# A change to a kernel

A Trainium2 kernel in raw Bass. Each change is traced through the code before it is run; then its result is given, and at the end why.

## The inputs

From the reference program:

~~~python
kernel_name = 'mk_vit_tower_cls_d1_tok_img512_r4_df463e'
~~~

The reference program's inputs, by name, type and shape:

~~~text
x: float32 [16, 1, 128, 128]
cls_tok: float32 [1, 1, 128]
L0_tok_W1_w: float32 [128, 256]
L0_tok_W1_b: float32 [128]
L0_tok_W1_sw: float32 [128, 256]
L0_tok_W1_sb: float32 [128]
L0_tok_W2_w: float32 [128, 256]
L0_tok_W2_b: float32 [128]
L0_tok_W2_sw: float32 [128, 256]
L0_tok_W2_sb: float32 [128]
L0_tok_W3_w: float32 [128, 128]
L0_tok_W3_b: float32 [128]
L0_tok_eps_in1: float32 [256]
L0_tok_eps_out1: float32 [128]
L0_tok_eps_in2: float32 [256]
L0_tok_eps_out2: float32 [128]
L0_attn_w_qkv: float32 [128, 384]
L0_attn_w_out: float32 [128, 128]
L0_attn_b_out: float32 [128]
L0_attn_norm_g: float32 [1, 8, 1, 1]
L0_attn_norm_b: float32 [1, 8, 1, 1]
L0_ffn_router_w: float32 [128, 8]
L0_ffn_w1: float32 [8, 128, 512]
L0_ffn_b1: float32 [8, 512]
L0_ffn_w2: float32 [8, 512, 128]
L0_ffn_b2: float32 [8, 128]
L0_ffn_gamma: float32 [8, 128]
L0_ffn_beta: float32 [8, 128]
~~~

## The kernel

This version passes the check below. Parts that the changes do not touch are left out, as marked.

~~~python
import math
from contextlib import ExitStack
import numpy as np
import concourse.bass as bass
from concourse import mybir
F32 = mybir.dt.float32
I32 = mybir.dt.int32
U32 = mybir.dt.uint32
ALU = mybir.AluOpType
ACT = mybir.ActivationFunctionType
AX = mybir.AxisListType
P = 128
IMAGES, SIDE, PATCH = 16, 128, 16
GRID = SIDE // PATCH
PATCHES = GRID * GRID
TOKENS = IMAGES * PATCHES
FEATURES = PATCH * PATCH
HALVES = FEATURES // P
TILES = TOKENS // P
CLS = TILES // 2
NT = TILES + 1
BANK = 512
CHUNKS = TOKENS // BANK
CT = TILES // CHUNKS
# ... lines 25 to 27 left out
GROUPS = 4
VW = 2 * HD + 2
GT = TILES // GROUPS
GI = IMAGES // GROUPS
EXPERTS, HIDDEN = 8, 512
FT = HIDDEN // P
CHUNK_AT = [0, CLS + 1]
ROUTED = [(0, CLS + 1), (CLS + 1, CLS + 1 + CT // 2), (CLS + 1 + CT // 2, NT)]
PARTS = len(ROUTED)
PART_AT, PART_T = [0, CLS + 1, CLS + 1 + CT // 2], [CT, CT // 2, CT // 2]
PATCH_TILE = [0, CT, CT + CT // 2]
PIECES = [(0, 2), (2, CLS + 1), (CLS + 1, CLS + 3), (CLS + 3, NT)]
PIECE_AT = [0, 2, CLS + 1, CLS + 3]
# ... lines 41 to 53 stand in the diff
BODY_COLS = [("w3T", P), ("b3", P), ("pos", P), ("ident", P), ("cls", P), ("wq", P), ("wk", P), ("wv", P),
             ("wout", P), ("bout", P), ("beta_rep", P), ("sel", NT), ("router", EXPERTS), ("mask", KEYS), ("inv_n", 1),
             ("par_scaled", 2), ("par", 2), ("g_tab", HP), ("b_tab", HP), ("b_col", 1)]
def columns(spec):
    at, found = 0, {}
    for name, width in spec:
        found[name] = (at, at + width)
        at += width
    return found, at
NOISE_AT, NOISE_W = columns(NOISE_COLS)
BODY_AT, BODY_W = columns(BODY_COLS)
def vit_tower(nc, patches, noise, body, b1, w1b1, w2, gb2, out):
    ctx = ExitStack()
    with ctx:
        def sb(name, shape, dtype=F32):
            return ctx.enter_context(nc.sbuf_tensor(name, shape, dtype))
        def sem(name):
            return ctx.enter_context(nc.semaphore(name))
        rows = nc.dram_tensor("rows", ((EXPERTS * SEG + 1) * P, ROW), F32, kind="Internal").ap()
        back = nc.dram_tensor("back", (P * K * NT, P), F32, kind="Internal").ap()
        pack = nc.dram_tensor("pack", (P, EXPERTS, PACK), F32, kind="Internal").ap()
# ... lines 75 to 88 left out
        D = sb("D", [P, GROUPS, HP, GI, PATCHES])
        SQ = sb("SQ", [P, GROUPS, HP, GI, PATCHES])
        SQ_flat = SQ[:, :, :, :, :].rearrange("p g h i k -> p (g h i k)")
        parts = SQ_flat
        g_sb = parts[:, 0 * TOKENS:1 * TOKENS]
        n_sb = parts[:, 1 * TOKENS:2 * TOKENS]
        e_sb = parts[:, 2 * TOKENS:3 * TOKENS]
        m_sb = parts[:, 3 * TOKENS:4 * TOKENS]
        pairs = sb("pairs", [P, BANK])
        inv_pair = sb("inv_pair", [P, BANK // 2])
        last_parts = sb("last_parts", [P, 4 * TOKENS])
        r_sb = last_parts[:, 0:TOKENS]
        gn_sb = last_parts[:, TOKENS:2 * TOKENS]
        gT = sb("gT", [P, TOKENS])
# ... lines 103 to 122 left out
        after = sb("after", [P, PATCHES])
# ... lines 124 to 131 left out
        mu = sb("mu", [P, GROUPS, GT * HP, 2])
        m2 = sb("m2", [P, GROUPS, GT * HP, 2])
        ss = sb("ss", [P, GROUPS, GT * HP, 2])
        sd = sb("sd", [P, GROUPS, GT * HP, 2])
        rs = sb("rs", [P, GROUPS, GT * HP, 2])
        rg = sb("rg", [P, GROUPS, GT * HP, 2])
        mg = sb("mg", [P, GROUPS, GT * HP, 2])
        cf = sb("cf", [P, GROUPS, GT * HP, 2])
        att_eps = sb("att_eps", [P, 1])
        normed = [sb(f"normed{b}", [P, GT * P]) for b in range(2)]
        shifted = [sb(f"shifted{b}", [P, GT * P]) for b in range(2)]
        mixed = [sb(f"mixed{b}", [P, GT, P]) for b in range(2)]
        oT = xT_oT[:, 0:TOKENS]
        acc = sb("acc", [P, NT, P])
        x2k = sb("x2k", [P, NT, K, ROW])
        x2 = x2k[:, :, 0, 0:P]
        x2T = last_parts[:, 2 * TOKENS:3 * TOKENS]
        x2T_cls = sb("x2T_cls", [P, 1])
        blank = sb("blank", [P, SEG, ROW])
# ... lines 151 to 157 stand in the diff
        beta_sel = sb("beta_sel", [P, NT, P])
        lg = sb("lg", [P, NT, EXPERTS])
        top = sb("top", [P, NT, 8])
        top_at = sb("top_at", [P, NT, 8], U32)
        top_atf = sb("top_atf", [P, NT, K])
        dlt = sb("dlt", [P, NT])
        ex = sb("ex", [P, NT])
        den = sb("den", [P, NT])
        hot = sb("hot", [P, K, NT, EXPERTS])
        chosen = [sb(f"chosen{c}", [P, EXPERTS, b - a]) for c, (a, b) in enumerate(ROUTED)]
        upto_tile = [sb(f"upto_tile{c}", [P, EXPERTS, b - a]) for c, (a, b) in enumerate(ROUTED)]
        place = sb("place", [P, NT, EXPERTS])
        hot_place = sb("hot_place", [P, K, NT, EXPERTS])
        place_k = sb("place_k", [P, K, NT])
        row_at = sb("row_at", [P, K, NT], U32)
        over = sb("over", [P, EXPERTS, NT])
# ... lines 174 to 183 stand in the diff
        gate = sb("gate", [P, NT, EXPERTS])
        gateT = sb("gateT", [P, P])
        moe_eps = sb("moe_eps", [P, 1])
        w2_all = sb("w2_all", [P, EXPERTS, FT, P])
# ... lines 188 to 194 stand in the diff
        LN2_TILES = [(CLS, CLS + 1)] + [(a, a + GT) for a in GROUP_AT]
        D_flat = D[:, :, :, :, :].rearrange("p g h i k -> p (g h i k)")
        packed = [(D_flat, last_parts)[b % 2][:, b // 2 * PACK:(b // 2 + 1) * PACK] for b in range(NW)]
        token_cols = SQ_flat[:, K * NT * P:(K + 1) * NT * P]
        picks = [x for x in (xT_oT[:, 0:NT * P], xn[:, :, :].rearrange("p t d -> p (t d)"), h[:, :, :].rearrange("p t d -> p (t d)"))]
        SUM_BANK = [0, 1, 4]
        back_sb = SQ_flat[:, 0:K * NT * P].rearrange("p (k t d) -> p k t d", k=K, d=P)
        xg = [sb(f"xg{b}", [P, ROW]) for b in range(SLOTS)]
        xgT = [sb(f"xgT{b}", [P, P]) for b in range(2)]
        hid = [sb(f"hid{b}", [P, FT, P]) for b in range(2)]
        xgb = [sb(f"xgb{b}", [P, P]) for b in range(3)]
        y = [sb(f"y{b}", [P, P]) for b in range(2)]
        u = [sb(f"u{b}", [P, P]) for b in range(2)]
        kTm_flat = kTm[:, :, :, :].rearrange("p i a r -> p (i a r)")
        z = [(kTm_flat, gT)[b // 16][:, b % 16 * P:(b % 16 + 1) * P] for b in range(SLOTS)]
# ... lines 210 to 232 left out
        gate_read, exp_done, mish_dve, gn_done, gT_done = (
            sem("gate_read"), sem("exp_done"), sem("mish_dve"), sem("gn_done"), sem("gT_done"))
# ... lines 235 to 243 left out
        scores_ps, D_done, squared, o_ps, sums_ps, vsum_ps = (
            sem("scores_ps"), sem("D_done"), sem("squared"), sem("o_ps"), sem("sums_ps"), sem("vsum_ps"))
# ... lines 246 to 256 left out
        count_steps, slots_done = sem("count_steps"), sem("slots_done")
# ... lines 258 to 261 left out
        packed_up, tables_set, upto_set = sem("packed_up"), sem("tables_set"), sem("upto_set")
        dispatched, cls_dispatched = sem("dispatched"), sem("cls_dispatched")
        xg_loaded = [sem(f"xg_loaded{b}") for b in range(ROW_SEMS + LOCAL)]
        pack_loaded = [sem(f"pack_loaded{b}") for b in range(NW)]
# ... lines 266 to 269 left out
            sem("u_done"), sem("z_done"))
        z_sent = sem("z_sent")
        token_cols_set, picked, picked_sums = sem("token_cols_set"), sem("picked"), sem("picked_sums")
        back_in, picks_added, first_added, both_added, stored = (
            [sem(f"back_in{n}") for n in range(len(PIECES))], sem("picks_added"), sem("first_added"), sem("both_added"), sem("stored"))
        bn1_done, bn2_done = sem("bn1_done"), sem("bn2_done")
        def noise_weights(x):
            return x.rearrange("p (s k n) -> p s k n", s=2, k=2)
        def store_stripe(queue, n, b):
            queue.dma_start(out[4 * n + b:4 * (n + 1):2, 1:KEYS, :].rearrange("t r d -> r t d"),
                            acc[PATCHES * b:PATCHES * (b + 1), PIECE_AT[n]:PIECE_AT[n] + 2, :]).then_inc(stored, 16)
        def row_sem(j):
# ... lines 282 to 287 stand in the diff
            if row_loads(j) > 1:
                queue.wait_ge(xg_loaded[row_sem(j)], 16)
            queue.dma_start(xg[j][:, :], rows.rearrange("(t p) d -> t p d", p=P)[bass.ds(tile_j, 1), :, :]
                            .rearrange("a p d -> (a p) d")).then_inc(xg_loaded[row_sem(j)], 16)
        def load_back(queue, n):
            a, b = PIECES[n]
            queue.wait_ge(z_sent, 16 * SENT)
            queue.dma_start(back_sb[:, :, a:b, :], back.rearrange("(p k t) d -> p k t d", k=K, t=NT)[:, :, a:b, :]
                            ).then_inc(back_in[n], 16)
        block = ctx.enter_context(nc.Block())
        @block.sync
        def _(sp):
            sp.dma_start(noise_sb[:, NF0:NOISE_W], noise[:, NF0:NOISE_W]).then_inc(factors_in, 16)
            for k in range(2):
                sp.dma_start(noise_weights(noise_sb[:, 0:NF0])[:, :, k, :], noise_weights(noise[:, 0:NF0])[:, :, k, :]).then_inc(noise_in[k], 16)
                sp.dma_start(xT[:, k, :, :], patches[:, k, :, :]).then_inc(patches_in[k], 16)
            sp.dma_start(body_sb[:, :], body).then_inc(body_in, 16)
            sp.dma_start(w2_all[:, :, :, :], w2).then_inc(w2_loaded, 16)
            sp.wait_ge(w2_loaded, 16)
            sp.wait_ge(blank_set, 2)
            for e in range(EXPERTS):
                sp.dma_start(rows[0:EXPERTS * SEG * P, :].rearrange("(e p r) d -> e p (r d)", e=EXPERTS, p=P)[e],
                             blank[:, :, :].rearrange("p r d -> p (r d)")).then_inc(rows_blank, 16)
            sp.dma_start(rows[EXPERTS * SEG * P:(EXPERTS * SEG + 1) * P, :], blank[:, 0, :]).then_inc(rows_blank, 16)
            sp.wait_ge(zeros_set, 1)
            sp.dma_start(back.rearrange("(p n) d -> p n d", p=P), zeros[:, :].unsqueeze(1).to_broadcast([P, K * NT, P])).then_inc(back_blank, 16)
            sp.dma_start(pack[:, :, 0:HIDDEN + FT], w1b1).then_inc(packed_up, 16)
# ... lines 315 to 320 stand in the diff
            sp.wait_ge(gate_set, 1)
            sp.wait_ge(x2_twice, 1)
            for k in range(K):
# ... lines 324 to 347 stand in the diff
                sp.wait_ge(both_added, n + 1)
                store_stripe(sp, n, 0)
                if n == 1:
                    sp.dma_start(out[:, 0:1, :].rearrange("t r d -> r t d"),
                                 acc[0:1, CLS:CLS + 1, :].to_broadcast([1, IMAGES, P])).then_inc(stored, 16)
            sp.wait_ge(stored, 16 * (2 * len(PIECES) + 1))
        @block.gpsimd
        def _(pool):
            nc.gpsimd.memset(e_base[:, :], math.e).then_inc(pow_const, 1)
            nc.gpsimd.iota(after_raw[:, :], [[1, PATCHES]], 0, -1, allow_small_or_imprecise_dtypes=True).then_inc(after_iota, 1)
            nc.gpsimd.iota(n_raw[:, :], [[0, 1]], 2, 1, allow_small_or_imprecise_dtypes=True).then_inc(after_iota, 1)
            nc.gpsimd.memset(vb[:, :, :, :], 0.0).then_inc(vb_zero, 1)
            nc.gpsimd.memset(blank[:, :, :], 0.0).then_inc(blank_set, 1)
            nc.gpsimd.iota(x2k[:, :, :, P].bitcast(U32), [[1, NT], [NT, K]], 0, K * NT).then_inc(tables_set, 1)
# ... lines 362 to 374 stand in the diff
            pool.wait_ge(blank_set, 1)
            nc.gpsimd.memset(blank[:, :, P:P + 1].bitcast(U32), SKIP).then_inc(blank_set, 1)
            pool.wait_ge(pow_const, 1)
            def dispatch(t, c):
                pool.wait_ge(row_at_done, c + 1)
                pool.wait_ge(gate_set, c + 1)
                pool.wait_ge(x2_twice, c + 1)
                for k in range(K):
                    nc.gpsimd.indirect_dma_start(
                        rows, bass.IndirectOffsetOnAxis(ap=row_at[:, k, t:t + 1], axis=0), x2k[:, t, k, :], None,
                        bounds_check=EXPERTS * SEG * P - 1, oob_is_err=False).then_inc(dispatched, 16)
            pool.wait_ge(rows_blank, 16 * (EXPERTS + 1))
            pool.wait_ge(tables_set, TABLES)
# ... lines 388 to 398 left out
            pool.wait_ge(sums_ps, GROUPS)
            nc.gpsimd.iota(token_cols, [[1, NT * P]], 0, 0, allow_small_or_imprecise_dtypes=True).then_inc(token_cols_set, 1)
            pool.wait_ge(back_blank, 16)
            def with_bias(j):
                pool.wait_ge(xg_loaded[row_sem(j)], 16 * row_loads(j))
                pool.wait_ge(pack_loaded[j % NW], 16 * (j // NW + 1))
                if j >= 3:
                    pool.wait_ge(y_done, j - 2)
                nc.gpsimd.tensor_tensor(xgb[j % 3][:, :], xg[j][:, 0:P], packed[j % NW][:, HIDDEN + FT + P:PACK],
                                        ALU.add).then_inc(xgb_done, 1)
            def send(j):
                pool.wait_ge(z_done, j + 1)
                nc.gpsimd.indirect_dma_start(
                    back, bass.IndirectOffsetOnAxis(ap=xg[j][:, P:P + 1].bitcast(U32), axis=0), z[j], None,
                    bounds_check=P * K * NT - 1, oob_is_err=False).then_inc(z_sent, 16)
            for j in range(SLOTS):
                with_bias(j)
                if 2 <= j < SENT + 2:
                    send(j - 2)
        @block.scalar
        def _(act):
# ... lines 420 to 454 left out
            act.wait_ge(tables_set, TABLES)
            nc.scalar.activation(v_rep[:, :], ones[:, :], ACT.Copy, scale=v_cls_b[:, 0:1]).then_inc(cls_done, 1)
            def copy_norm(c):
                act.wait_ge(xnT_ps, c + 2)
                act.wait_ge(neg_set, 1)
                nc.scalar.activation(xsT[:, 8 * c:8 * (c + 1), :, :],
                                     ps[:, XN_BANK[c], :].rearrange("p (i r) -> p i r", r=PATCHES).unsqueeze(2).to_broadcast([P, 8, 2, PATCHES]),
# ... lines 462 to 481 left out
            def square(g):
                act.wait_ge(D_done, g + 1)
                nc.scalar.activation(SQ[:, g, :, :, :], D[:, g, :, :, :], ACT.Square).then_inc(squared, 1)
# ... lines 485 to 535 left out
            copy_norm2(1)
            norm2_deviation(4)
            twice(1)
            nc.scalar.activation(table_scrap[:, 3:4], zeros[:, 0:1], ACT.Exp)
            exp_gates(1)
            copy_norm2(2)
            twice(2)
            act.wait_ge(body_in, 16)
            for t in range(NT):
                last = nc.scalar.activation(beta_sel[0:E1, t, :], bd("beta_rep", E1), ACT.Copy, scale=bd("sel", E1)[:, t:t + 1])
            last.then_inc(beta_sel_done, 1)
            exp_gates(2)
            nc.scalar.activation(table_scrap[:, 4:5], zeros[:, 0:1], ACT.Sqrt)
# ... lines 549 to 555 stand in the diff
                act.wait_ge(pack_loaded[j % NW], 16 * (j // NW + 1))
                if j >= 2:
                    act.wait_ge(y_ps, j - 1)
                for f in range(FT):
                    act.wait_ge(hid_ps, 2 * j + f // 2 + 1)
                    nc.scalar.activation(hid[j % 2][:, f, :], ps[:, 2 + 2 * (j % 2) + f // 2, f % 2 * P:(f % 2 + 1) * P], ACT.Relu,
                                         bias=packed[j % NW][:, HIDDEN + f:HIDDEN + f + 1]).then_inc(hid_done, 1)
            def deviation(j):
                act.wait_ge(y_var, j + 1)
                nc.scalar.activation(ysd[j % 2][:, :], ymv[j % 2][:, 1:2], ACT.Sqrt, bias=moe_eps[:, 0:1]).then_inc(y_sd, 1)
            def scaled(j):
                act.wait_ge(u_done, j + 1)
                nc.scalar.activation(z[j], u[j % 2][:, :], ACT.Copy, scale=yg[j % 2][:, 0:1]).then_inc(z_done, 1)
            for j in range(SLOTS + 2):
                if j >= 2:
                    deviation(j - 2)
                if j < SLOTS:
# ... lines 573 to 581 left out
        def _(dve):
# ... lines 583 to 590 left out
            nc.vector.scalar_tensor_tensor(out=f_abs[:, :], in0=raw, scalar=-1.0, in1=raw, op0=ALU.mult, op1=ALU.max
                                           ).then_inc(f_abs_done, 1)
            dve.wait_ge(f_parts, 2)
            nc.vector.tensor_tensor(f_noise[:, :], f_root[:, :], f_sign[:, :], ALU.mult).then_inc(f_done, 1)
            dve.wait_ge(f_done, 1)
            for k in range(2):
                dve.wait_ge(noise_in[k], 16)
                nc.vector.tensor_tensor(
                    sw_eo[:, 2 * k:2 * k + 2, :], nz("sw").rearrange("p (k n) -> p k n", n=P)[:, 2 * k:2 * k + 2, :],
                    fz("eo_row")[:, k * P:(k + 1) * P].unsqueeze(1).to_broadcast([P, 2, P]), ALU.mult
                ).then_inc(f_done, 1)
                dve.wait_ge(f_done, 2 + k)
                for half in range(2 * k, 2 * k + 2):
                    nc.vector.scalar_tensor_tensor(out=w_noisy[:, half, :], in0=sw_eo[:, half, :], scalar=fz("ei")[:, half:half + 1],
                                                   in1=nz("w")[:, half * P:(half + 1) * P], op0=ALU.mult, op1=ALU.add
                                                   ).then_inc(w_done, 1)
            nc.vector.tensor_tensor(b_noisy[:, :], nz("sb"), fz("eo_col"), ALU.mult).then_inc(f_done, 1)
            dve.wait_ge(f_done, 4)
            nc.vector.tensor_tensor(b_noisy[:, :], b_noisy[:, :], nz("b"), ALU.add).then_inc(b_done, 1)
# ... lines 610 to 612 left out
            for half in range(2):
                rows64 = slice(PATCHES * half, PATCHES * (half + 1))
                nc.vector.tensor_scalar(after[rows64, :], after_raw[rows64, :], float(-PATCHES * half), None, ALU.is_ge
                                        ).then_inc(after_set, 1)
                nc.vector.tensor_scalar(n_col[rows64, :], n_raw[rows64, :], float(-PATCHES * half), None, ALU.add
# ... lines 618 to 622 left out
            def stats(src, sem_done, n, tiles=LN_TILES):
                a, b = tiles[n]
# ... lines 625 to 630 left out
            def normalise(dst, src, sd_sem, rstd_sem, out_sem, n, tiles=LN_TILES):
                a, b = tiles[n]
# ... lines 633 to 635 left out
                for t in range(a, b):
                    nc.vector.tensor_scalar(dst[:, t, :], src[:, t, :], mv[:, t, 0:1], rstd[:, t:t + 1],
                                            ALU.subtract, ALU.mult).then_inc(out_sem, 1)
            Q = BANK // 4
            def recip_of(c):
                n, m, r = n_sb[:, c * BANK:(c + 1) * BANK], m_sb[:, c * BANK:(c + 1) * BANK], r_sb[:, c * BANK:(c + 1) * BANK]
                pair = pairs[:, :]
                nc.vector.scalar_tensor_tensor(out=pair[:, 0:2 * Q], in0=n[:, 0:2 * Q], scalar=2.0, in1=m[:, 2 * Q:4 * Q],
                                               op0=ALU.add, op1=ALU.mult).then_inc(recip_steps, 1)
                dve.wait_ge(recip_steps, 7 * c + 1)
                nc.vector.tensor_tensor(pair[:, 2 * Q:3 * Q], pair[:, 0:Q], pair[:, Q:2 * Q], ALU.mult).then_inc(recip_steps, 1)
# ... lines 647 to 649 left out
                nc.vector.tensor_tensor(inv_pair[:, 0:Q], pair[:, 3 * Q:4 * Q], pair[:, Q:2 * Q], ALU.mult
                                        ).then_inc(recip_steps, 1)
                nc.vector.tensor_tensor(inv_pair[:, Q:2 * Q], pair[:, 3 * Q:4 * Q], pair[:, 0:Q], ALU.mult
                                        ).then_inc(recip_steps, 1)
                dve.wait_ge(recip_steps, 7 * c + 5)
                nc.vector.tensor_tensor(r[:, 0:2 * Q], inv_pair[:, :], m[:, 2 * Q:4 * Q], ALU.mult
                                        ).then_inc(recip_steps, 1)
                nc.vector.scalar_tensor_tensor(out=r[:, 2 * Q:4 * Q], in0=n[:, 0:2 * Q], scalar=2.0, in1=inv_pair[:, :],
                                               op0=ALU.add, op1=ALU.mult).then_inc(recip_steps, 1)
                dve.wait_ge(recip_steps, 7 * c + 7)
            def mish_start(c):
# ... lines 661 to 665 left out
                nc.vector.scalar_tensor_tensor(out=n_sb[:, sl], in0=e_sb[:, sl], scalar=2.0, in1=e_sb[:, sl],
                                               op0=ALU.add, op1=ALU.mult).then_inc(mish_dve, 1)
                dve.wait_ge(mish_dve, 3 * c + 2)
                nc.vector.tensor_scalar(m_sb[:, last_half], n_sb[:, last_half], 2.0, None, ALU.add).then_inc(mish_dve, 1)
                dve.wait_ge(mish_dve, 3 * c + 3)
            def mish_end(c):
                sl = slice(c * BANK, (c + 1) * BANK)
                dve.wait_ge(gate_read, c + 1)
                nc.vector.tensor_tensor(gn_sb[:, sl], g_sb[:, sl], n_sb[:, sl], ALU.mult).then_inc(gn_done, 1)
                dve.wait_ge(gn_done, c + 1)
                nc.vector.tensor_tensor(gn_sb[:, sl], gn_sb[:, sl], r_sb[:, sl], ALU.mult).then_inc(gT_done, 1)
                dve.wait_ge(gT_done, 2 * c + 1)
                dve.wait_ge(inner_ps, c + 1)
                nc.vector.scalar_tensor_tensor(out=gT[:, sl], in0=ps[:, 2 * c + 1, :], scalar=b_noisy[:, 1:2],
                                               in1=gn_sb[:, sl], op0=ALU.add, op1=ALU.mult).then_inc(gT_done, 1)
            def embed(c):
                dve.wait_ge(h_ps, c + 1)
                nc.vector.tensor_tensor(h[:, CHUNK_AT[c]:CHUNK_AT[c] + CT, :],
                                        ps[:, 4 + c, :].rearrange("p (t d) -> p t d", d=P),
                                        posb[:, :].unsqueeze(1).to_broadcast([P, CT, P]), ALU.add).then_inc(h_done, 1)
                dve.wait_ge(h_done, c + 1)
                stats(h, (bn1_done, ln_stats), c + 1)
            def evict(g):
                dve.wait_ge(scores_ps, g + 1)
                dve.wait_ge(after_set, 8)
                nc.vector.tensor_tensor(
                    D[:, g, :, :, :], ps[:, 0:HP, 0:GI * PATCHES].rearrange("p h (i k) -> p h i k", k=PATCHES),
                    after[:, :].unsqueeze(1).unsqueeze(1).to_broadcast([P, HP, GI, PATCHES]), ALU.mult).then_inc(D_done, 1)
            def head_sums(g):
# ... lines 695 to 697 left out
                nc.vector.tensor_scalar(mu[:, g, :, :], sums, bd("inv_n"), None, ALU.mult).then_inc(head_steps, 1)
                dve.wait_ge(head_steps, 8 * g + 1)
                nc.vector.tensor_tensor(m2[:, g, :, :], mu[:, g, :, :], sums, ALU.mult).then_inc(head_steps, 1)
                dve.wait_ge(head_steps, 8 * g + 2)
                nc.vector.tensor_tensor(ss[:, g, :, :], squares, m2[:, g, :, :], ALU.subtract).then_inc(ss_done, 1)
            def mix(g):
                b = g % 2
                per_head = [gb_row[:, s, :].rearrange("p (h a) -> p h a", a=2).unsqueeze(1).to_broadcast([P, GT, HP, 2]) for s in range(2)]
# ... lines 706 to 710 left out
                nc.vector.tensor_tensor(tiles_of_heads(rg), tiles_of_heads(rs), per_head[0], ALU.mult).then_inc(head_steps, 1)
                dve.wait_ge(head_steps, 8 * g + 4)
                nc.vector.tensor_tensor(mg[:, g, :, :], mu[:, g, :, :], rg[:, g, :, :], ALU.mult).then_inc(head_steps, 1)
                nc.vector.tensor_tensor(
# ... lines 715 to 717 left out
                    rg[:, g, :, :].unsqueeze(3).to_broadcast([P, GT * HP, 2, HD]), ALU.mult).then_inc(head_steps, 1)
                dve.wait_ge(head_steps, 8 * g + 5)
                nc.vector.tensor_tensor(tiles_of_heads(cf), per_head[1], tiles_of_heads(mg), ALU.subtract).then_inc(head_steps, 1)
                dve.wait_ge(head_steps, 8 * g + 7)
                dve.wait_ge(vsum_ps, g + 1)
                nc.vector.tensor_tensor(
                    shifted[b][:, :].rearrange("p (n d) -> p n d", d=HD), ps[:, 6 + b, 0:GT * P].rearrange("p (n d) -> p n d", d=HD),
                    cf[:, g, :, :].rearrange("p n a -> p (n a)").unsqueeze(2).to_broadcast([P, GT * HEADS, HD]), ALU.mult
# ... lines 726 to 729 left out
                nc.vector.tensor_tensor(mixed[b][:, :, :], normed[b][:, :].rearrange("p (t d) -> p t d", d=P),
                                        shifted[b][:, :].rearrange("p (t d) -> p t d", d=P), ALU.add).then_inc(mixed_done, 1)
# ... lines 732 to 737 left out
            nc.vector.tensor_tensor(hb_cls[0:1, :], bd("cls", 1), bd("bout", 1), ALU.add).then_inc(consts_set, 1)
            heads = body_sb[:, BODY_AT["g_tab"][0]:BODY_AT["b_tab"][1]].rearrange("p (s h) -> p s h", s=2)
            for a in range(2):
                nc.vector.tensor_scalar(gb_tmp[:, :, :, a], heads, ident[:, PATCHES * a:PATCHES * a + 1], None, ALU.mult
                                        ).then_inc(head_set, 1)
            nc.vector.tensor_tensor(posb[:, :], bd("pos"), bd("b3"), ALU.add).then_inc(consts_set, 1)
# ... lines 744 to 752 left out
            nc.vector.tensor_tensor(acc[0:1, CLS, :], ps[0:1, 7, P:2 * P], hb_cls[0:1, :], ALU.add).then_inc(acc_done, 1)
            dve.wait_ge(after_set, 8)
            nc.vector.scalar_tensor_tensor(out=tab[:, :], in0=ps[:, 7, P:2 * P], scalar=n_col[:, 0:1], in1=bd("bout"),
                                           op0=ALU.mult, op1=ALU.add).then_inc(tab_set, 1)
# ... lines 757 to 763 left out
            def residual_sums(g):
                at = GROUP_AT[g]
                dve.wait_ge(proj_ps, g + 2)
                nc.vector.tensor_tensor(acc[:, at:at + GT, :], ps[:, 6 + g % 2, GT * P:2 * GT * P].rearrange("p (t d) -> p t d", d=P),
                                        h[:, at:at + GT, :], ALU.add).then_inc(acc_done, 1)
# ... lines 769 to 772 left out
            def choose(c):
# ... lines 774 to 776 left out
                dve.wait_ge(tables_set, TABLES)
# ... lines 778 to 780 left out
                if c == 0:
                    nc.vector.tensor_copy(lg[:, CLS, :], slot[:, 0:EXPERTS]).then_inc(lg_done, 1)
# ... lines 783 to 785 left out
                for t in range(a, b):
                    nc.vector.max(top[:, t, :], lg[:, t, :]).then_inc(topped, 1)
                dve.wait_ge(topped, b)
                nc.vector.tensor_tensor(dlt[:, a:b], top[:, a:b, 1], top[:, a:b, 0], ALU.subtract).then_inc(dlt_done, 1)
                for t in range(a, b):
                    nc.vector.max_index(top_at[:, t, :], top[:, t, :], lg[:, t, :]).then_inc(top_index, 1)
                dve.wait_ge(top_index, b)
                nc.vector.tensor_copy(top_atf[:, a:b, :], top_at[:, a:b, 0:K]).then_inc(top_cast, 1)
            def rank_tables(c):
# ... lines 795 to 797 left out
                for k in range(K):
                    nc.vector.tensor_tensor(hot[:, k, a:b, :], iota[:, a:b, :],
                                            top_atf[:, a:b, k:k + 1].to_broadcast([P, n, EXPERTS]), ALU.is_equal
                                            ).then_inc(hot_done, 1)
                dve.wait_ge(hot_done, [2, 5, 7][c])
                if c == 0:
                    nc.vector.tensor_scalar(hot[:, :, CLS, :], hot[:, :, CLS, :], ident[:, 0:1], None, ALU.mult).then_inc(hot_done, 1)
                    dve.wait_ge(hot_done, 3)
                nc.vector.tensor_tensor(chosen[c][:, :, :].rearrange("p e t -> p t e"), hot[:, 0, a:b, :], hot[:, 1, a:b, :], ALU.add
                                        ).then_inc(chosen_done, 1)
                dve.wait_ge(chosen_done, c + 1)
                nc.vector.tensor_tensor_scan(upto_tile[c][:, :, :].rearrange("p e t -> p (e t)"), keep[c][:, :, :].rearrange("p e t -> p (e t)"),
                                             chosen[c][:, :, :].rearrange("p e t -> p (e t)"), 0.0, ALU.mult, ALU.add
                                             ).then_inc(upto_done, 1)
            def gates(c):
                a, b = ROUTED[c]
                dve.wait_ge(exp_gate, c + 1)
                nc.vector.tensor_scalar(den[:, a:b], ex[:, a:b], 1.0, None, ALU.add).then_inc(den_done, 1)
# ... lines 816 to 818 left out
                nc.vector.tensor_tensor(x2k[:, a:b, 1, P + 1], ex[:, a:b], x2k[:, a:b, 0, P + 1], ALU.mult).then_inc(gate_set, 1)
            def places(c):
# ... lines 821 to 823 left out
                nc.vector.tensor_tensor(place[:, a:b, :], ps[:, RANK_BANK[c], 0:EXPERTS * n].rearrange("p (e t) -> p t e", t=n),
                                        seg_at[:, :].unsqueeze(1).to_broadcast([P, n, EXPERTS]), ALU.add).then_inc(place_done, 1)
                dve.wait_ge(place_done, c + 1)
                nc.vector.tensor_tensor(hot_place[:, :, a:b, :], hot[:, :, a:b, :],
                                        place[:, a:b, :].unsqueeze(1).to_broadcast([P, K, n, EXPERTS]), ALU.mult
                                        ).then_inc(place_k_done, 1)
                dve.wait_ge(place_k_done, 2 * c + 1)
                nc.vector.tensor_reduce(place_k[:, :, a:b], hot_place[:, :, a:b, :], AX.X, ALU.add).then_inc(place_k_done, 1)
                dve.wait_ge(place_k_done, 2 * c + 2)
                nc.vector.tensor_scalar(row_at[:, :, a:b], place_k[:, :, a:b], float(NOWHERE), None, ALU.add).then_inc(row_at_done, 1)
            def slot_tiles():
                def step(n):
# ... lines 836 to 864 stand in the diff
            head_sums(0)
            mix(0)
            head_sums(1)
            mix(1)
            residual_sums(0)
            normalise_group(0)
            residual_sums(1)
            normalise_group(1)
            evict(2)
            evict(3)
            choose(0)
            rank_tables(0)
# ... lines 877 to 879 left out
            gates(0)
            head_sums(3)
            mix(3)
            residual_sums(2)
            normalise_group(2)
            residual_sums(3)
            choose(1)
            normalise_group(3)
            rank_tables(1)
            gates(1)
            places(1)
            choose(2)
# ... lines 892 to 904 stand in the diff
                nc.vector.tensor_tensor(acc[:, at:at + CT, :], acc[:, at:at + CT, :],
                                        ps[:, [1, 2][c], :].rearrange("p (t d) -> p t d", d=P), ALU.add).then_inc(base_done, 1)
            nc.vector.tensor_tensor(acc[0:1, CLS, :], acc[0:1, CLS, :], ps[0:1, 5, 0:P], ALU.add).then_inc(base_done, 1)
            def turned(j):
                dve.wait_ge(xgT_ps, j + 1)
                nc.vector.tensor_copy(xgT[j % 2][:, :], ps[:, j % 2, 0:P]).then_inc(xgT_done, 1)
            def statistics(j):
                dve.wait_ge(y_ps, j + 1)
                dve.wait_ge(xgb_done, j + 1)
                nc.vector.tensor_tensor(y[j % 2][:, :], ps[:, 6 + j % 2, 0:P], xgb[j % 3][:, :], ALU.add).then_inc(y_done, 1)
                dve.wait_ge(y_done, j + 1)
                nc.vector.bn_stats(yst[j % 2][:, :], y[j % 2][:, :]).then_inc(y_stats, 1)
                dve.wait_ge(y_stats, j + 1)
                nc.vector.bn_aggr(ymv[j % 2][:, :], yst[j % 2][:, :]).then_inc(y_var, 1)
            def weighted(j):
# ... lines 920 to 922 left out
                nc.vector.scalar_tensor_tensor(out=u[j % 2][:, :], in0=y[j % 2][:, :], scalar=ymv[j % 2][:, 0:1],
                                               in1=packed[j % NW][:, HIDDEN + FT:HIDDEN + FT + P], op0=ALU.subtract, op1=ALU.mult
# ... lines 925 to 929 left out
                nc.vector.tensor_tensor(yg[j % 2][:, :], yrs[j % 2][:, :], xg[j][:, P + 1:P + 2], ALU.mult).then_inc(u_done, 1)
            def pick_rows(n):
                j = SENT + n
                dve.wait_ge(token_cols_set, 1)
                dve.wait_ge(xg_loaded[row_sem(j)], 16 * row_loads(j))
                nc.vector.tensor_scalar(picks[n], token_cols, xg[j][:, P + 2:P + 3], None, ALU.is_equal).then_inc(picked, 1)
            turned(0)
            for j in range(SLOTS + 2):
                if j + 1 < SLOTS:
# ... lines 939 to 946 left out
            for b in range(len(SUM_BANK)):
                dve.wait_ge(picked_sums, b + 1)
                lo, hi = 4 * b, min(4 * b + 4, NT)
                nc.vector.tensor_tensor(acc[:, lo:hi, :], acc[:, lo:hi, :],
                                        ps[:, SUM_BANK[b], 0:(hi - lo) * P].rearrange("p (t d) -> p t d", d=P), ALU.add
                                        ).then_inc(picks_added, 1)
            dve.wait_ge(picks_added, len(SUM_BANK))
            for n, (a, b) in enumerate(PIECES):
                dve.wait_ge(back_in[n], 16)
                nc.vector.tensor_tensor(acc[:, a:b, :], acc[:, a:b, :], back_sb[:, 0, a:b, :], ALU.add).then_inc(first_added, 1)
                dve.wait_ge(first_added, n + 1)
                nc.vector.tensor_tensor(acc[:, a:b, :], acc[:, a:b, :], back_sb[:, 1, a:b, :], ALU.add).then_inc(both_added, 1)
        @block.tensor
        def _(pe):
# ... lines 961 to 988 left out
            def class_rows():
                pe.wait_ge(cls_done, 3)
                pe.wait_ge(tables_set, TABLES)
# ... lines 992 to 995 left out
            def embed(c):
                pe.wait_ge(body_in, 16)
                pe.wait_ge(gT_done, 2 * (c + 1))
# ... lines 999 to 1013 left out
            def q_and_k(c):
                pe.wait_ge(xnT_done, c + 2)
                pe.wait_ge(*[(gT_done, 2), (D_done, 2)][c])
# ... lines 1017 to 1030 left out
            def scores(g):
                pe.wait_ge(q_done, g // 2 + 1)
                pe.wait_ge(k_done, 2 * (g // 2 + 1))
                if g == 0:
                    pe.wait_ge(gT_done, 4)
                if g == 2:
                    pe.wait_ge(v_done, 2 * GROUPS)
# ... lines 1038 to 1046 left out
            def sum_values(g):
# ... lines 1048 to 1058 left out
                mm(ps[:, 6 + g % 2, GT * P:2 * GT * P], ident, tab[:, :].unsqueeze(1).to_broadcast([P, GT, P]),
                   start=True, stop=False).then_inc(vsum_ps, 1)
            def weigh(g):
# ... lines 1062 to 1073 left out
                last.then_inc(o_ps, 1)
            def sum_squares(g):
                pe.wait_ge(squared, g + 1)
# ... lines 1077 to 1093 left out
            def turn_norm2(c):
                if c == 0:
                    pe.wait_ge(oT_done, 2)
                else:
                    pe.wait_ge(D_done, GROUPS)
# ... lines 1099 to 1113 left out
            def rank(c):
                a, b = ROUTED[c]
                pe.wait_ge(tables_set, TABLES)
                n = b - a
                to = ps[:, RANK_BANK[c], 0:EXPERTS * n]
                if c == 0:
                    pe.wait_ge(D_done, GROUPS)
                for p in range(c):
                    pe.wait_ge(upto_done, p + 1)
                    mm(to, ones[:, :], upto_tile[p][:, :, ROUTED[p][1] - ROUTED[p][0] - 1:ROUTED[p][1] - ROUTED[p][0]].to_broadcast([P, EXPERTS, n]),
# ... lines 1124 to 1178 left out
            for c in range(PARTS):
                last = mm(ps[:, COUNT_BANK, 0:EXPERTS], ones[:, :], upto_tile[c][:, :, ROUTED[c][1] - ROUTED[c][0] - 1],
                          start=(c == 0), stop=(c == PARTS - 1))
# ... lines 1182 to 1189 left out
            mm(ps[0:1, 5, 0:P], gateT[0:E1, 0:1], beta_sel[0:E1, CLS, :], start=True, stop=True).then_inc(beta_ps, 1)
            def turn_slots(j):
                pe.wait_ge(xg_loaded[row_sem(j)], 16 * row_loads(j))
                if j >= 2:
                    pe.wait_ge(xgT_done, j - 1)
                nc.tensor.transpose(ps[:, j % 2, 0:P], xg[j][:, 0:P], ident).then_inc(xgT_ps, 1)
            def first_product(j):
                pe.wait_ge(xgT_done, j + 1)
                pe.wait_ge(pack_loaded[j % NW], 16 * (j // NW + 1))
                if j >= 2:
                    pe.wait_ge(hid_done, FT * (j - 1))
                for f in range(FT):
                    last = mm(ps[:, 2 + 2 * (j % 2) + f // 2, f % 2 * P:(f % 2 + 1) * P], packed[j % NW][:, f * P:(f + 1) * P],
# ... lines 1203 to 1210 stand in the diff
                    pe.wait_ge(hid_done, FT * j + f + 1)
                    last = mm(ps[:, 6 + j % 2, 0:P], hid[j % 2][:, f, :],
# ... lines 1213 to 1219 stand in the diff
            pe.wait_ge(base_done, 3)
            turn_slots(0)
            for j in range(SLOTS + 1):
                if j + 1 < SLOTS:
                    turn_slots(j + 1)
                if j < SLOTS:
                    first_product(j)
                if j >= 1:
                    second_product(j - 1)
            pe.wait_ge(hid_done, FT * SLOTS)
            for n in range(LOCAL):
                pe.wait_ge(picked, n + 1)
                pe.wait_ge(z_done, SENT + n + 1)
                for t in range(NT):
                    last = mm(ps[:, SUM_BANK[t // 4], t % 4 * P:(t % 4 + 1) * P], picks[n][:, t * P:(t + 1) * P], z[SENT + n],
                              start=(n == 0 and t % 4 == 0),
                              stop=(n == LOCAL - 1 and (t % 4 == 3 or t == NT - 1)))
                    if n == LOCAL - 1 and (t % 4 == 3 or t == NT - 1):
                        last.then_inc(picked_sums, 1)
def constants():
# ... lines 1240 to 1246 left out
    sel = (np.arange(P)[:, None] // EXPERTS) == np.arange(TILES + 1)[None, :]
    f = np.float32
    return {"sel": sel.astype(f), "eye": np.tile(np.eye(EXPERTS, dtype=f).reshape(1, -1), (P, 1)), "pos": np.tile(pe, (2, 1)), "ident": np.eye(P, dtype=f), "mask": mask.astype(f),
            "inv_n": (1.0 / (row + 2.0))[:, None].astype(f), "par_scaled": (par * float(P) ** -0.5).astype(f),
            "par": par.astype(f), "iota": np.tile(np.arange(EXPERTS, dtype=f), (P, 1))}
def pack(spec, parts):
# ... lines 1253 to 1258 left out
def kernel(**inputs):
# ... lines 1260 to 1267 left out
    noise = pack(NOISE_COLS, {
# ... lines 1269 to 1278 left out
    body = pack(BODY_COLS, dict(
# ... lines 1280 to 1282 left out
        beta_rep=np.tile(a["L0_ffn_beta"], (TILES + 1, 1)), gamma_rows=np.tile(a["L0_ffn_gamma"], (TILES + 1, 1)),
        b2_rows=np.tile(a["L0_ffn_b2"], (TILES + 1, 1)),
# ... lines 1285 to 1302 left out
~~~

## The check

Each version is built for the chip and then run in the instruction-level simulator with its race detector on. The run must end, and the outputs must be finite and agree with the reference within bounds. A version can fail by a data race, a semaphore race, a deadlock, NaN or inf, wrong values, a read of memory that it has not written, or a refusal by the build. The simulator fills memory that was never written with NaN and refuses most reads of bytes that still belong to an earlier tile.

## Change 1, to the kernel above

~~~diff
--- before.py
+++ after.py
@@ -41,13 +41,15 @@
 K = 2
 SEG = NT
 ROW = P + 3
-SLOTS = (K * (TOKENS + 1) + EXPERTS * (P - 1)) // P
+FIXED = 5
+FREE = (K * (TOKENS + 1) + (EXPERTS - FIXED) * (P - 1)) // P
+SLOTS = FIXED + FREE
 LOCAL = 3
 SENT = SLOTS - LOCAL
 NOWHERE = 16384
 SKIP = 1 << 20
 PACK = HIDDEN + FT + 2 * P
-NW, AHEAD, FIRST_ROWS, ROW_SEMS = 10, 5, 8, 13
+NW, FIRST_ROWS, ROW_SEMS = 10, 7, 13
 LN1_EPS, LN2_EPS, ATT_EPS, MOE_EPS = 1e-5, 1e-5, 1e-8, 1e-6
 EXP_CAP = 16384.0
 NOISE_COLS = [("w", 4 * P), ("sw", 4 * P), ("ei", 4), ("eo_row", 2 * P), ("eo_col", 2), ("b", 2), ("sb", 2)]
@@ -151,7 +153,8 @@
         ones = sb("ones", [P, P])
         upto = sb("upto", [P, P])
         seg_at = sb("seg_at", [P, EXPERTS])
-        thr = sb("thr", [P, NT])
+        thr = sb("thr", [P, EXPERTS, NT])
+        seg_tiles = sb("seg_tiles", [P, EXPERTS])
         slot = sb("slot", [P, SLOTS])
         iota = sb("iota", [P, NT, EXPERTS])
         keep = [sb(f"keep{c}", [P, EXPERTS, b - a]) for c, (a, b) in enumerate(ROUTED)]
@@ -174,10 +177,10 @@
         tiles_of = sb("tiles_of", [P, EXPERTS])
         tiles_upto = sb("tiles_upto", [P, EXPERTS])
         spare = sb("spare", [P, EXPERTS])
-        past = sb("past", [P, SLOTS, EXPERTS - 1])
-        expert_f = sb("expert_f", [P, SLOTS])
-        skipped = sb("skipped", [P, SLOTS, EXPERTS - 1])
-        tile_f = sb("tile_f", [P, SLOTS])
+        past = sb("past", [P, FREE, EXPERTS - 1])
+        expert_f = sb("expert_f", [P, FREE])
+        skipped = sb("skipped", [P, FREE, EXPERTS - 1])
+        tile_f = sb("tile_f", [P, FREE])
         expert_of = sb("expert_of", [P, 32], I32)
         tile_of = sb("tile_of", [P, 32], I32)
         gate_k = sb("gate_k", [P, K, NT, EXPERTS])
@@ -188,7 +191,7 @@
         V_BANK = [6, 7, 2, 3]
         Q_BANK, K_BANK, XN_BANK = [0, 0], [1, 1], [6, 3]
         WARM, KEEP_WARM, REWARM = 16, [11, 10, 4, 8], 10
-        TABLES = 7 + PARTS
+        TABLES = 8 + PARTS
         X2_BANK, LG_BANK, RANK_BANK, COUNT_BANK, GATE_BANK = [5, 0, 4], [7, 1, 5], [2, 3, 6], 0, 7
         LN_TILES = [(CLS, CLS + 1), (0, CT), (CLS + 1, NT)]
         GROUP_AT = [CHUNK_AT[g // 2] + GT * (g % 2) for g in range(GROUPS)]
@@ -282,6 +285,9 @@
             return j if j < ROW_SEMS else j - ROW_SEMS if j < SENT else ROW_SEMS + j - SENT
         def row_loads(j):
             return 2 if ROW_SEMS <= j < SENT else 1
+        def four_values(engine, table, s, top):
+            return nc.values_load_multi_w_load_instructions(
+                table[0:1, s // 4 * 4:min(s // 4 * 4 + 4, FREE)], engines=(engine,), min_val=0, max_val=top)[1]
         def load_rows(queue, j, tile_j):
             queue.wait_ge(cls_dispatched, 16 * K)
             queue.wait_ge(dispatched, 16 * K * TILES)
@@ -315,6 +321,11 @@
             sp.dma_start(pack[:, :, HIDDEN + FT:PACK],
                          gb2.rearrange("e g d -> e (g d)").unsqueeze(0).to_broadcast([P, EXPERTS, 2 * P])).then_inc(packed_up, 16)
             sp.wait_ge(packed_up, 32)
+            sp.wait_ge(gT_done, 4)
+            sp.wait_ge(o_ps, GROUPS - 1)
+            sp.wait_ge(squared, GROUPS - 1)
+            for j in range(FIXED):
+                sp.dma_start(packed[j], pack[:, j, :]).then_inc(pack_loaded[j], 16)
             sp.wait_ge(rows_blank, 16 * (EXPERTS + 1))
             sp.wait_ge(tables_set, TABLES)
             sp.wait_ge(row_at_done, 1)
@@ -324,24 +335,34 @@
                 row_k = sp.value_load(row_at[0:1, k, CLS:CLS + 1], min_val=0, max_val=EXPERTS * SEG * P - 1)
                 sp.dma_start(rows[bass.ds(row_k, 1), :], x2k[0:1, CLS, k, :]).then_inc(cls_dispatched, 16)
             sp.wait_ge(slots_done, 2)
+            experts, tiles = {}, {}
+            def expert_at(s):
+                if s not in experts:
+                    for i, x in enumerate(four_values(mybir.EngineType.SP, expert_of, s, EXPERTS - 1)):
+                        experts[s // 4 * 4 + i] = x
+                return experts[s]
+            def tile_at(s):
+                if s not in tiles:
+                    for i, x in enumerate(four_values(mybir.EngineType.SP, tile_of, s, EXPERTS * SEG)):
+                        tiles[s // 4 * 4 + i] = x
+                return tiles[s]
             def load_pack(j):
-                expert_j = sp.value_load(expert_of[0:1, j:j + 1], min_val=0, max_val=EXPERTS - 1)
+                expert_j = expert_at(j - FIXED)
                 if j >= NW:
                     sp.wait_ge(u_done, j - NW + 1)
                 sp.dma_start(packed[j % NW], pack[:, bass.ds(expert_j, 1), :].rearrange("p a n -> p (a n)")
                              ).then_inc(pack_loaded[j % NW], 16)
-            for j in range(AHEAD):
+            for j in range(FIXED, FIRST_ROWS):
                 load_pack(j)
-            for j in range(AHEAD, SLOTS):
-                if j + FIRST_ROWS - AHEAD < SENT:
-                    tile_j = sp.value_load(tile_of[0:1, j + FIRST_ROWS - AHEAD:j + FIRST_ROWS - AHEAD + 1],
-                                           min_val=0, max_val=EXPERTS * SEG)
-                    load_rows(sp, j + FIRST_ROWS - AHEAD, tile_j)
-                if AHEAD < j <= AHEAD + LOCAL:
-                    local = SENT + j - AHEAD - 1
-                    tile_j = sp.value_load(tile_of[0:1, local:local + 1], min_val=0, max_val=EXPERTS * SEG)
-                    load_rows(sp, local, tile_j)
+            tile_at(FIRST_ROWS - FIXED)
+            sp.wait_ge(xg_loaded[row_sem(2)], 16)
+            for j in range(FIRST_ROWS, SLOTS):
+                if j < SENT:
+                    load_rows(sp, j, tile_at(j - FIXED))
                 load_pack(j)
+                if FIRST_ROWS <= j < FIRST_ROWS + LOCAL:
+                    local = SENT + j - FIRST_ROWS
+                    load_rows(sp, local, tile_at(local - FIXED))
             load_back(sp, 0)
             load_back(sp, 2)
             for n in range(len(PIECES)):
@@ -362,13 +383,16 @@
             nc.gpsimd.iota(x2k[:, :, :, P + 2], [[P, NT], [0, K]], 0, 1, allow_small_or_imprecise_dtypes=True).then_inc(tables_set, 1)
             nc.gpsimd.iota(upto[:, :], [[1, P]], 0, -1, allow_small_or_imprecise_dtypes=True).then_inc(upto_set, 1)
             nc.gpsimd.iota(seg_at[:, :], [[SEG * P, EXPERTS]], -NOWHERE, 0, allow_small_or_imprecise_dtypes=True).then_inc(tables_set, 1)
-            nc.gpsimd.iota(thr[:, :], [[P, NT]], 0, 0, allow_small_or_imprecise_dtypes=True).then_inc(tables_set, 1)
+            nc.gpsimd.iota(thr[:, :, :], [[0, EXPERTS], [P, NT]], 0, 0, allow_small_or_imprecise_dtypes=True).then_inc(upto_set, 1)
+            nc.gpsimd.memset(seg_tiles[:, 0:EXPERTS], float(SEG)).then_inc(upto_set, 1)
             nc.gpsimd.iota(slot[:, :], [[1, SLOTS]], 0, 0, allow_small_or_imprecise_dtypes=True).then_inc(tables_set, 1)
             nc.gpsimd.iota(iota[:, :, :], [[0, NT], [1, EXPERTS]], 0, 0, allow_small_or_imprecise_dtypes=True).then_inc(upto_set, 1)
             nc.gpsimd.memset(ones[:, :], 1.0).then_inc(tables_set, 1)
             for c in range(PARTS):
                 nc.gpsimd.memset(keep[c][:, :, :], 1.0).then_inc(upto_set, 1)
-            pool.wait_ge(upto_set, 2 + PARTS)
+            pool.wait_ge(upto_set, 4 + PARTS)
+            nc.gpsimd.memset(thr[:, 0:FIXED, 0:1], float(NOWHERE)).then_inc(tables_set, 1)
+            nc.gpsimd.memset(seg_tiles[:, FIXED - 1:FIXED], float(SEG - 1)).then_inc(tables_set, 1)
             nc.gpsimd.tensor_scalar(upto[:, :], upto[:, :], 0.0, -1.0, ALU.is_gt, ALU.add).then_inc(tables_set, 1)
             for c in range(PARTS):
                 nc.gpsimd.memset(keep[c][:, :, 0:1], 0.0).then_inc(tables_set, 1)
@@ -549,7 +573,7 @@
             act.wait_ge(gateT_ps, 1)
             nc.scalar.copy(gateT[0:E1, :], ps[0:E1, GATE_BANK, 0:P]).then_inc(gateT_done, 1)
             act.wait_ge(slots_done, 2)
-            first_tiles = [act.value_load(tile_of[0:1, j:j + 1], min_val=0, max_val=EXPERTS * SEG) for j in range(FIRST_ROWS)]
+            first_tiles = [j * SEG for j in range(FIXED)] + list(four_values(mybir.EngineType.Activation, tile_of, 0, EXPERTS * SEG))
             for j in range(FIRST_ROWS):
                 load_rows(act, j, first_tiles[j])
             def units(j):
@@ -836,29 +860,29 @@
                     dve.wait_ge(count_steps, n)
                 dve.wait_ge(place_ps, PARTS + 1)
                 nc.vector.tensor_tensor(over[:, :, :], ps[:, COUNT_BANK, 0:EXPERTS].unsqueeze(2).to_broadcast([P, EXPERTS, NT]),
-                                        thr[:, :].unsqueeze(1).to_broadcast([P, EXPERTS, NT]), ALU.is_gt).then_inc(count_steps, 1)
+                                        thr[:, :, :], ALU.is_gt).then_inc(count_steps, 1)
                 step(1)
                 nc.vector.tensor_reduce(tiles_of[:, :], over[:, :, :], AX.X, ALU.add).then_inc(count_steps, 1)
                 step(2)
                 nc.vector.tensor_tensor_scan(tiles_upto[:, :], ones[:, 0:EXPERTS], tiles_of[:, :], 0.0, ALU.mult, ALU.add
                                              ).then_inc(count_steps, 1)
-                nc.vector.tensor_scalar(spare[:, :], tiles_of[:, :], -1.0, float(SEG), ALU.mult, ALU.add).then_inc(count_steps, 1)
+                nc.vector.tensor_tensor(spare[:, :], seg_tiles[:, :], tiles_of[:, :], ALU.subtract).then_inc(count_steps, 1)
                 step(4)
-                nc.vector.tensor_tensor(past[:, :, :], slot[:, :].unsqueeze(2).to_broadcast([P, SLOTS, EXPERTS - 1]),
-                                        tiles_upto[:, 0:EXPERTS - 1].unsqueeze(1).to_broadcast([P, SLOTS, EXPERTS - 1]), ALU.is_ge
+                nc.vector.tensor_tensor(past[:, :, :], slot[:, 0:FREE].unsqueeze(2).to_broadcast([P, FREE, EXPERTS - 1]),
+                                        tiles_upto[:, 0:EXPERTS - 1].unsqueeze(1).to_broadcast([P, FREE, EXPERTS - 1]), ALU.is_ge
                                         ).then_inc(count_steps, 1)
                 step(5)
                 nc.vector.tensor_reduce(expert_f[:, :], past[:, :, :], AX.X, ALU.add).then_inc(count_steps, 1)
                 nc.vector.tensor_tensor(skipped[:, :, :], past[:, :, :],
-                                        spare[:, 0:EXPERTS - 1].unsqueeze(1).to_broadcast([P, SLOTS, EXPERTS - 1]), ALU.mult
+                                        spare[:, 0:EXPERTS - 1].unsqueeze(1).to_broadcast([P, FREE, EXPERTS - 1]), ALU.mult
                                         ).then_inc(count_steps, 1)
                 step(7)
-                nc.vector.tensor_copy(expert_of[:, 0:SLOTS], expert_f[:, :]).then_inc(slots_done, 1)
+                nc.vector.tensor_copy(expert_of[:, 0:FREE], expert_f[:, :]).then_inc(slots_done, 1)
                 nc.vector.tensor_reduce(tile_f[:, :], skipped[:, :, :], AX.X, ALU.add).then_inc(count_steps, 1)
                 step(8)
-                nc.vector.tensor_tensor(tile_f[:, :], tile_f[:, :], slot[:, :], ALU.add).then_inc(count_steps, 1)
+                nc.vector.tensor_tensor(tile_f[:, :], tile_f[:, :], slot[:, 1:FREE + 1], ALU.add).then_inc(count_steps, 1)
                 step(9)
-                nc.vector.tensor_scalar(tile_of[:, 0:SLOTS], tile_f[:, :], float(EXPERTS * SEG), None, ALU.min).then_inc(slots_done, 1)
+                nc.vector.tensor_scalar(tile_of[:, 0:FREE], tile_f[:, :], float(EXPERTS * SEG), None, ALU.min).then_inc(slots_done, 1)
             evict(1)
             normalise(x2, acc, ln2_sd, ln2_rstd, x2_done, 0)
             normalise(xn, h, ln_sd, ln_rstd, xn_done, 2)
@@ -892,13 +916,13 @@
             rank_tables(2)
             gates(2)
             places(2)
-            slot_tiles()
             dve.wait_ge(gate_set, PARTS)
             for k in range(K):
                 nc.vector.tensor_tensor(gate_k[:, k, :, :], hot[:, k, :, :],
                                         x2k[:, :, k, P + 1:P + 2].to_broadcast([P, NT, EXPERTS]), ALU.mult).then_inc(gate_k_done, 1)
             dve.wait_ge(gate_k_done, 2)
             nc.vector.tensor_tensor(gate[:, :, :], gate_k[:, 0, :, :], gate_k[:, 1, :, :], ALU.add).then_inc(gates_done, 1)
+            slot_tiles()
             dve.wait_ge(beta_ps, 1)
             for c in range(CHUNKS):
                 at = CHUNK_AT[c]
@@ -1203,8 +1227,15 @@
                               xgT[j % 2][:, :], start=True, stop=True)
                     if f % 2 == 1:
                         last.then_inc(hid_ps, 1)
+            w2_experts = {}
             def second_product(j):
-                expert_j = pe.value_load(expert_of[0:1, j:j + 1], min_val=0, max_val=EXPERTS - 1)
+                if j < FIXED:
+                    expert_j = j
+                else:
+                    if j not in w2_experts:
+                        for i, x in enumerate(four_values(mybir.EngineType.PE, expert_of, j - FIXED, EXPERTS - 1)):
+                            w2_experts[FIXED + (j - FIXED) // 4 * 4 + i] = x
+                    expert_j = w2_experts[j]
                 if j >= 2:
                     pe.wait_ge(y_done, j - 1)
                 for f in range(FT):
@@ -1213,7 +1244,7 @@
                               w2_all[:, bass.ds(expert_j, 1), f, :].rearrange("p a n -> p (a n)"),
                               start=(f == 0), stop=(f == FT - 1))
                 last.then_inc(y_ps, 1)
-            pe.wait_ge(dispatched, 16 * K * TILES)
+            pe.wait_ge(dispatched, 16 * (K * TILES - 3))
             keep_warm(REWARM, 7)
             pe.wait_ge(slots_done, 2)
             pe.wait_ge(w2_loaded, 16)
~~~

### Trace

1. The diff in order.
 - Constants: FIXED=5, FREE, SLOTS; AHEAD goes, FIRST_ROWS goes 8 to 7.
 - `thr` becomes [P,EXPERTS,NT]; `seg_tiles` is new; `past`, `expert_f`, `skipped`, `tile_f` are sized by FREE.
 - TABLES goes 7+PARTS to 8+PARTS.
 - `four_values` loads up to four table entries.
 - SP: waits on `gT_done`, `o_ps`, `squared`, then five early loads into `packed[0..4]` on `pack_loaded[0..4]`.
 - SP: cached expert and tile values, a wait on `xg_loaded[2]`, a reordered load loop.
 - Pool: `thr` and `seg_tiles` fills, `upto_set` wait 4+PARTS.
 - ACT: first tiles are constants plus four values.
 - DVE: `slot_tiles` arithmetic, and its move after `gate`.
 - PE: `second_product` expert values; the `dispatched` wait drops from 16*K*TILES to 16*(K*TILES-3).

2. Sizes. TOKENS=1024, TILES=8, CLS=4, NT=SEG=9. The old SLOTS is (2050+1016)//128=23. The new FREE is (2050+381)//128=18, so SLOTS=23 and SENT=20 as before. Five experts get one fixed tile each; the remaining tiles number at most 2431/128, so 18 free slots hold them. `thr` grows by 8*9*4-36=252 bytes a partition and the FREE-sized tables shrink; no space question arises.

3. Pool tables. `upto_set` receives `upto`, `thr`, `seg_tiles`, `iota` and three `keep` fills: 7, which equals 4+PARTS. Could the second memsets overtake the first fills? `pool.wait_ge(upto_set, 4 + PARTS)` stands between them. `tables_set` receives two x2k iotas, `seg_at`, `slot`, `ones`, `thr` memset, `seg_tiles` memset, `upto`, three `keep`: 11=8+3. DVE reads `thr`, `slot` and `seg_tiles` after `dve.wait_ge(tables_set, TABLES)` in choose. The count is exact.

4. Slot arithmetic. With `thr[:, 0:5, 0]`=16384 the first tile of experts 0 to 4 is not counted. For free slot s in expert e<5 the tile should be 9e+1+s-sum. The code gives the sum of (9-tiles_of) over past experts, plus `slot[:, 1:FREE + 1]`=s+1: equal. For e>=5, past contains expert 4 with 8-tiles_of, which cancels the 1: equal. Surplus slots give expert 7, a tile past its count or the clamp at 72, both blank. Fixed slots use j*SEG. Step counts: over 1, reduce 2, scan 3, spare 4, past 5, expert_f 6, skipped 7, tile_f 8, add 9; each `step(n)` matches, and spare sits after step(2). Values hold.

5. Value loads. For s=16 the slice is 16:min(20,18), two values; `expert_of` columns 0:18 are written. On PE, j=5 loads keys 5..8, j=9 loads 9..12, j=21 loads 21,22. On SP, tile_at(15) at j=7 fetches 12..15, tile_at(16) fetches 16,17. ACT gets 5+4 values and uses 7. Loads follow `slots_done` 2 on each engine. SP asks for 18+18+2 values against about 40 in the earlier code, so the number held does not grow.

6. Early packs. PACK=772. `packed[0],[2],[4]` are D columns 0:2316, `packed[1],[3]` are last_parts 0:1544. With HP=4, a D group is 1024 columns, so 2316 ends in group 2. Could group 2 still be read? ACT squares it and PE weighs it; `sp.wait_ge(o_ps, GROUPS - 1)` and `sp.wait_ge(squared, GROUPS - 1)` need three of each. For last_parts, r_sb and gn_sb are last read by the second gT product, which brings `gT_done` to 4. `packed_up` 32 is the full total for the pack writes. x2T begins at column 2048, outside. No overlap remains.

7. Could SP's new waits hang? `o_ps` 3 needs evict(2) and weigh(2), on which no printed line puts an SP transfer issued later. The wait on `xg_loaded[2]` is fed by ACT, whose load_rows needs `cls_dispatched`, issued by SP earlier, and `dispatched`. load_pack(10) waits `u_done` 1; by then rows 0..10, locals 20..22 and packs 0..9 have been issued. Row 13 reuses semaphore 0 only after its 16 is seen. Progress is available.

8. The slot_tiles move. It reads COUNT_BANK 0 in PSUM. PE next writes bank 0 in turn_slots(0), after `slots_done` 2 and `base_done` 3, both later than that read. Gate work uses bank 7 and 1, 2, 5. The beta products read gateT before `keep_warm(REWARM, 7)`, so ACT's copy out of bank 7 must have ended; the wait itself is among left-out lines.

9. The PE wait. `pe.wait_ge(dispatched, 16 * (K * TILES - 3))` is 16*13=208, while the semaphore climbs to 256. It is fed by `dispatch(t, c)`: per tile two indirect transfers, each `.then_inc(dispatched, 16)`. Parts give 8, 4 and 4 transfers. Between transfers pool waits `row_at_done`, `gate_set`, `x2_twice`, none of which waits for an earlier transfer's completion. Could 208 identify a definite set of thirteen? The sixteen can be in flight together. The Trainium skill's DMA page says each transfer's 16 is made of separate engine increments, that two transfers in flight sharing one semaphore let a later one fill an earlier one's count, and that nothing orders transfers across the 16 engines. So 208 can be met by any mix among the last transfers.

10. Does the purpose excuse it? Only keep_warm follows, and data are guarded by `slots_done`, `w2_loaded` and `xg_loaded`, so values do not depend on it. But the ambiguity is in the semaphore itself: a wait that different increments can meet. Every other printed wait on a semaphore with several transfers in flight uses the full total: `packed_up` 32, `rows_blank` 16*9, `z_sent` 16*SENT, `cls_dispatched` 16*K, `stored` 16 * (2 * len(PIECES) + 1), and load_rows' `dispatched` 16*K*TILES. Where partial progress matters there are separate semaphores: `noise_in[k]`, `xg_loaded[...]`, `back_in[n]`. No line closes the 208.

11. Weighing. Slot arithmetic, early packs and table counts close. The partial wait on `dispatched` stands open on every schedule as an ambiguous count, independent of values. The remaining doubt is whether the detector treats pool-queue transfers as completing in issue order. The forecast is a semaphore race at that PE wait.

Verdict before the run: it fails with a semaphore race (chance of passing: 24 in 100).

### Result

The version failed with a semaphore race.

~~~text
SemaphoreRace: PE (I-2851) waits for semaphore $200 dispatched >= 208, which can be met by Pool (I-726) (incremented it to 16), Pool (I-729) (incremented it to 32), Pool (I-735) (incremented it to 48), Pool (I-738) (incremented it to 64), Pool (I-744) (incremented it to 80), Pool (I-747) (incremented it to 96), Pool (I-753) (incremented it to 112), Pool (I-756) (incremented it to 128), Pool (I-762) (incremented it to 144), Pool (I-765) (incremented it to 160), Pool (I-771) (incremented it to 176), Pool (I-774) (incremented it to 192), Pool (I-780) (incremented it to 208) and also by Pool (I-738) (incremented it to 64), Pool (I-744) (incremented it to 80), Pool (I-747) (incremented it to 96), Pool (I-753) (incremented it to 112), Pool (I-756) (incremented it to 128), Pool (I-762) (incremented it to 144), Pool (I-765) (incremented it to 160), Pool (I-771) (incremented it to 176), Pool (I-7
~~~

## Trying a fix

Steps 9 and 10 found this fault: the PE wait for `dispatched >= 208`, 13 of 16 transfers, can be met by different sets of Pool increments; the message is cut inside the second. Only the total of 256, as in `load_rows`, is definite, and it needs no other edit.

~~~diff
--- before.py
+++ after.py
@@ -1245,5 +1245,5 @@
                               start=(f == 0), stop=(f == FT - 1))
                 last.then_inc(y_ps, 1)
-            pe.wait_ge(dispatched, 16 * (K * TILES - 3))
+            pe.wait_ge(dispatched, 16 * K * TILES)
             keep_warm(REWARM, 7)
             pe.wait_ge(slots_done, 2)
~~~

All sixteen Pool transfers must finish for 256, so only one set of increments meets the wait. Pool does not need the later PE work to issue them, so no hang is expected. The partial waits on `o_ps` and `squared` count in-order engine increments and stay definite. The remaining risk is a second fault in the early packs, the reordered loads or the shared value loads that the first message hid. Chance of passing: 88 in 100.

The patched version passed the check.

The run confirms that the full total closes the race and that no second fault shows in the simulator; the patched version was not run on a chip. The patch cures the fault. It gives up one part of the change: `keep_warm(REWARM, 7)` again starts only after the last three transfers as well. The rest of the change passed with it. No other printed wait needs mending.

## Why change 1 failed

For a wait for at least a count of transfers still in flight, an increment that the wait does not count is safe only when it is ordered after the wait or after the increments that are counted. The message applies this rule. At the lowered count the three transfers left over were ordered after neither, since no printed line in `dispatch` waits for an earlier transfer to complete or for anything that PE does after the wait. Before the change no increment was left over.

On a chip the release point would vary, but printed lines show only `keep_warm(REWARM, 7)` before further waits on `slots_done`, `w2_loaded`, `base_done` and `xg_loaded`. So only the checker likely objects.

The trace in hindsight. The forecast was right, and step 9 decided it. Step 5 does not support "so the number held does not grow": its 38 against 40 counts requests. The earlier SP code loaded each table value just before its use, while the new code reads up to four values at a time and keeps them. Step 6's "With HP=4" rests on a left-out line; the printed D and SQ views show only that HP is at least 4. Step 6 also has `r_sb` last read by the second gT product; its last printed read is the product before, which brings `gT_done` to 3, so the wait for 4 still covers it. Step 8 leaned on left-out lines for bank 7, as it said. Step 9's "any mix among the last transfers" is too narrow: the second set in the message starts at `I-738`, the fourth of the first set. Step 11's doubt is settled: the checker does not take Pool transfers as completing in issue order.

To carry over. When a change lowers a wait on a semaphore shared by several transfers in flight, check whether the new count fixes one set of transfers; a count below the full total does not, even if the wait guards no data, unless the transfers left over are ordered after the wait or after the ones counted.
